# A change to a kernel

A Trainium2 kernel in Tile. Each change is traced through the code before it is run; then its result is given, and at the end why.

## The inputs

From the reference program:

~~~python
kernel_name = 'mk_xattn_ffn_d4_seqx_r4_09db22'
~~~

The reference program's inputs, by name, type and shape:

~~~text
x: float32 [4, 512, 256]
ctx_1024: float32 [4, 64, 256]
L0_xattn_Wq: float32 [256, 256]
L0_xattn_bq: float32 [256]
L0_xattn_Wkv: float32 [256, 512]
L0_xattn_bkv: float32 [512]
L0_xattn_Wo: float32 [256, 256]
L0_xattn_bo: float32 [256]
L0_ffn_router_w: float32 [256, 8]
L0_ffn_gate_proj: float32 [8, 256, 704]
L0_ffn_up_proj: float32 [8, 256, 704]
L0_ffn_down_proj: float32 [8, 704, 256]
L1_xattn_fm_w: float32 [16, 16]
L1_xattn_fm_b: float32 [16]
L1_xattn_fc_w: float32 [256, 512]
L1_xattn_fc_b: float32 [256]
L1_ffn_w_ln1: float32 [256]
L1_ffn_w_ln2: float32 [256]
L1_ffn_W_kvd: float32 [256, 64]
L1_ffn_W_qd: float32 [256, 64]
L1_ffn_W_ku: float32 [64, 128]
L1_ffn_W_qu: float32 [64, 128]
L1_ffn_W_vu: float32 [64, 256]
L1_ffn_W_ropeq: float32 [64, 128]
L1_ffn_W_ropek: float32 [256, 128]
L1_ffn_W_o: float32 [256, 256]
L1_ffn_Wg_s: float32 [256, 256]
L1_ffn_Wu_s: float32 [256, 256]
L1_ffn_Wd_s: float32 [256, 256]
L1_ffn_Wg_r: float32 [7, 256, 256]
L1_ffn_Wu_r: float32 [7, 256, 256]
L1_ffn_Wd_r: float32 [7, 256, 256]
L1_ffn_W_router: float32 [256, 7]
L1_ffn_routing_bias: float32 [7]
L2_ffn_w_gate: float32 [704, 256]
L2_ffn_w_up: float32 [704, 256]
L2_ffn_w_down: float32 [256, 704]
L3_xattn_w_q: float32 [256, 256]
L3_xattn_b_q: float32 [256]
L3_xattn_w_k: float32 [256, 256]
L3_xattn_b_k: float32 [256]
L3_xattn_w_v: float32 [256, 256]
L3_xattn_b_v: float32 [256]
L3_xattn_w_o: float32 [256, 256]
L3_xattn_b_o: float32 [256]
L3_ffn_Wg: float32 [256, 8]
L3_ffn_W1: float32 [8, 256, 512]
L3_ffn_W2: float32 [8, 256, 512]
L3_ffn_W3: float32 [8, 512, 256]
~~~

## The kernel

This version passes the check below. Parts that the changes do not touch are left out, as marked.

~~~python
from contextlib import ExitStack, contextmanager
from types import SimpleNamespace
import numpy as np
import concourse.bass as bass
import concourse.tile as tile
from concourse import mybir
from concourse._compat import with_exitstack
F32 = mybir.dt.float32
BF16 = mybir.dt.bfloat16
I32 = mybir.dt.int32
PE, SP = mybir.EngineType.PE, mybir.EngineType.SP
AF = mybir.ActivationFunctionType
ALU = mybir.AluOpType
AX = mybir.AxisListType
PSUM = bass.MemoryType.PSUM
DRAM = bass.MemoryType.DRAM
P = 128
B, S, E = 4, 512, 256
SC = 64
NH, HD = 16, 16
NT = B * S // P
GT = S // P
NC = E // P
NEG = -1.0e30
# ... lines 25 to 27 left out
A_MAX, A_SUM, A_ONE, A_TWO, A_END = 0, 2 * P, 2 * P + 64, 4 * P + 64, 8 * P + 64
# ... lines 29 to 32 left out
def _constants():
# ... lines 34 to 48 left out
        for dv, at in ((HD, A_ONE), (2 * HD, A_TWO)):
# ... lines 50 to 54 left out
    turn = np.where(np.arange(half) < half // 2, -1.0, 1.0).astype(np.float32)
    rope = np.stack([np.cos(ang), np.sin(ang) * turn], axis=1).astype(np.float32)
    return c, caus, a, rope.reshape(GT, P, 2, half).transpose(1, 0, 2, 3)
def _prepare(x):
# ... lines 59 to 67 left out
    def packed(name, G, U, D):
        n, _, F = G.shape
# ... lines 70 to 85 left out
    def turned(w):
        return w.reshape(w.shape[0], NH, 2, 4)[:, :, ::-1].reshape(w.shape)
# ... lines 88 to 135 left out
    def tile(self, shape, dtype, tag=None, name=None):
        return self.pool.tile(shape, dtype, tag=self.tag, name=name)
class Net:
# ... lines 139 to 162 left out
        self.rows = self.load("rows", [P, n_rows], nc.scalar, d["rows"].partition_broadcast(P))
# ... lines 164 to 171 left out
        self.ident = self.cst[:, C_ID : C_ID + P]
# ... lines 173 to 180 left out
    def banks(self, mm=0, tr=0, acc=0, **more):
        with ExitStack() as stack:
            def pool(name, n):
                return Banks(stack.enter_context(self.tc.tile_pool(name=name, bufs=n, space=PSUM)), name)
            self.mm = pool("mm", mm)
            self.tr = pool("tr", tr) if tr else self.mm
            self.acc = pool("acc", acc) if acc else self.mm
            for name, n in more.items():
                setattr(self, name, pool(name, n))
            yield
    @contextmanager
    def in_order(self):
        traced = self.nc.cur_bb.bb.instructions
        before = traced[-1]
        yield
        start = next(k for k in reversed(range(len(traced))) if traced[k] is before) + 1
        last = None
        how = mybir.DependencyInfo(mybir.DependencyClass.NoSync, mybir.DependencyReason.DATA)
        for i in traced[start:]:
            if i.engine == PE:
                if last is not None:
                    self.tc.add_manual_dep(i, last.name, how, reason="as written")
                last = i
# ... lines 204 to 207 left out
    def load_w(self, name, n, eng, tag=None, pool=None):
        rows = self.d[name].shape[0]
# ... lines 210 to 227 left out
    def clear_regions(self, pool):
# ... lines 229 to 231 left out
        rows = self.xs.rearrange("(n p a) e -> n p a e", p=P, a=8)
        for n in range(rows.shape[0]):
            nc.sync.dma_start(rows[n], z[:, None].to_broadcast([P, 8, E]))
    def layernorm(self, g, out):
# ... lines 236 to 241 left out
        sd = self.sm("ln_sd", [P, GT])
# ... lines 243 to 271 left out
            ps = self.tr.tile([P, S], F32, tag="tr", name="ps_xT")
# ... lines 273 to 307 left out
            k = pool.tile([P, B * SC], F32, tag="kT", name="kT")
# ... lines 309 to 311 left out
    def keys_features(self, pool):
        nc = self.nc
        kbd = [self.keys_tile(pool, s) for s in range(2)]
        for o in range(NC):
            ps = self.mm.tile([P, 512], F32, name="ps_kf")
            nc.tensor.matmul(ps[:, : B * SC], self.fw, self.ctxT2[:, o, :, 0], start=True, stop=True)
            for s, (sign, bias) in enumerate(((1.0, self.vec(V_FMB)), (-1.0, self.nfmb))):
                k = pool.tile([P, B * SC], F32, tag="kT", name="kT")
                nc.scalar.activation(k, ps[:, : B * SC], AF.Exp, bias=bias, scale=sign)
                self.by_head(kbd[s], k, o)
        return kbd
    def values_linear(self, pool, b, Wkv, bv):
        nc = self.nc
        ps = self.mm.tile([P, 512], F32, name="ps_v")
# ... lines 326 to 334 left out
        nc.vector.tensor_tensor(v, ps[:, :E], self.row(bv), ALU.add)
        va = pool.tile([P, NH, HD], F32, tag="va", name="va")
        self.pair_rows(va, v.rearrange("p (h d) -> p h d", d=HD))
        return va
    def values_features(self, pool, b):
        nc = self.nc
        ps = self.mm.tile([P, 512], F32, name="ps_vf")
# ... lines 342 to 350 left out
        nc.vector.tensor_tensor(z, ps[:, :E], self.row(R_FMB), ALU.add)
        va = pool.tile([P, NH, 2 * HD], F32, tag="va", name="vf")
        for s, sign in enumerate((1.0, -1.0)):
            e = pool.tile([P, E], F32, tag="ve", name="ve")
            nc.scalar.activation(e, z, AF.Exp, scale=sign)
            self.pair_rows(va, e.rearrange("p (h d) -> p h d", d=HD), col=s * HD)
        return va
    def query_linear(self, Wq, bq):
        nc = self.nc
        def query(pool, xT):
            q = pool.tile([P, NC, S], F32, tag="q0", name="q0")
            for o in range(NC):
                ps = self.mm.tile([P, S], F32, name="ps_q")
# ... lines 364 to 370 left out
    def query_features(self, pool, xT):
        nc = self.nc
        qs = [pool.tile([P, NC, S], F32, tag=f"q{s}", name=f"q{s}") for s in range(2)]
        for o in range(NC):
            ps = self.mm.tile([P, S], F32, name="ps_qf")
            nc.tensor.matmul(ps, self.fw, xT[:, o], start=True, stop=True)
            for s, (sign, bias) in enumerate(((1.0, self.vec(V_FMB)), (-1.0, self.nfmb))):
                nc.scalar.activation(qs[s][:, o], ps, AF.Exp, bias=bias, scale=sign)
        return qs
    def ctx_largest(self, st, k, mxs):
        nc = self.nc
        ps = self.sc.tile([P, 4, 2, NC, P], F32, name="ps_cs")
        for i in range(2):
            at = (2 * k + i) * P
            for o in range(NC):
                for s, q in enumerate(st.qs):
                    for r in range(4):
                        rows = slice(32 * r, 32 * r + 32)
                        nc.tensor.matmul(
                            ps[:, r, i, o],
                            q[rows, o, at : at + P],
                            self.kbd[s][rows, o, st.g].rearrange("p h s -> p (h s)"),
# ... lines 393 to 395 left out
        for i in range(2):
            nc.vector.tensor_reduce(
                mxs[2 * k + i][:, :, :4],
                ps[:, :, i].rearrange("p r o (h s) -> p r (o h) s", s=SC),
                AX.X,
                ALU.max,
                negate=True,
            )
    def ctx_turned(self, pool, st, mxs):
        ps = self.tr.tile([P, S], F32, name="ps_mT")
        for i, m in enumerate(mxs):
            self.nc.tensor.transpose(ps[:, i * P : (i + 1) * P], m.rearrange("p r c -> p (r c)"), self.ident)
        st.mT = pool.tile([P, S], F32, tag="mT", name="mT")
        self.nc.scalar.copy(st.mT, ps)
    def ctx_weights(self, pool, st, o, scale):
        nc = self.nc
        ps = self.sc.tile([P, 4, S], F32, name="ps_cx")
        for s, q in enumerate(st.qs):
            for r in range(4):
                rows = slice(32 * r, 32 * r + 32)
                k = self.kbd[s][rows, o, st.g].rearrange("p h s -> p (h s)")
                nc.tensor.matmul(ps[:, r], k, q[rows, o], start=(s == 0), stop=False)
        for r in range(4):
            rows = slice(32 * r, 32 * r + 32)
            m = self.pairs[rows, A_MAX + o * P : A_MAX + (o + 1) * P]
            nc.tensor.matmul(ps[:, r], m, st.mT[rows], start=False, stop=True)
        pr = pool.tile([P, 4, S], F32, tag="cpr", name="cpr", bufs=4)
        nc.scalar.activation(pr, ps, AF.Exp, scale=scale)
        st.pr.append(pr)
    def ctx_sums(self, pool, st):
        nc = self.nc
        ps = self.mm.tile([P, S], F32, name="ps_den")
        for o, pr in enumerate(st.pr):
            for r in range(4):
                nc.tensor.matmul(
                    ps[32 * r : 32 * r + 32],
                    self.pairs[:, A_SUM + 32 * o : A_SUM + 32 * (o + 1)],
                    pr[:, r],
                    start=(o == 0),
                    stop=(o == NC - 1),
                    tile_position=(0, 32 * r),
                )
        st.rs = pool.tile([P, S], F32, tag="crs", name="crs")
        nc.vector.reciprocal(st.rs, ps)
    def ctx_values(self, pool, st, dv, W):
        nc = self.nc
        nf, n = NH * dv // P, P // (2 * dv)
        at = A_ONE if dv == HD else A_TWO
        y = pool.tile([P, nf, S], F32, tag="cy", name="cy")
        for c in range(nf):
            bc = self.mm.tile([P, S], F32, name="ps_bc")
            nc.tensor.matmul(bc, self.pairs[:, at + c * P : at + (c + 1) * P], st.rs, start=True, stop=True)
            bs = pool.tile([P, S], F32, tag="cbs", name="cbs")
            nc.scalar.copy(bs, bc)
            ps = self.mm.tile([P, S], F32, name="ps_cy")
            for k in range(n):
                j = n * c + k
                nc.tensor.matmul(
                    ps[2 * dv * k : 2 * dv * (k + 1)],
                    st.va[:, 2 * j : 2 * j + 2].rearrange("p h d -> p (h d)"),
                    st.pr[j // 4][:, j % 4],
                    start=True,
                    stop=True,
                    tile_position=(0, 2 * dv * k),
                )
            nc.vector.tensor_tensor(y[:, c], ps, bs, ALU.mult)
            yield
        for k in range(GT // 2):
            po = self.mm.tile([P, 2, E], F32, name="ps_p")
            for i in range(2):
                tok = slice((2 * k + i) * P, (2 * k + i + 1) * P)
                for c in range(nf):
                    nc.tensor.matmul(po[:, i], y[:, c, tok], W[:, c], start=(c == 0), stop=(c == nf - 1))
            for i in range(2):
                x = self.x[st.g * GT + 2 * k + i]
                nc.vector.tensor_tensor(x, po[:, i], x, ALU.add)
            yield
    def ctx_heads(self, pool, st, query, values, bias, before):
        g = st.g
        if before:
            before(pool, g)
        xn = self.xn_tile()
        self.layernorm(g, xn)
        for i in range(GT):
            x = self.x[g * GT + i]
            self.nc.gpsimd.tensor_tensor(x, x, self.row(bias), ALU.add)
        yield
        xT = self.transposed(xn)
        yield
        st.qs = query(pool, xT)
        yield
        st.va = values(pool, g)
        yield
    def xattn(self, keys, query, values, scale, dv, W, bias, before=None, after=None):
        with self.tc.tile_pool(name="xattn", bufs=2) as pool, self.banks(mm=4, sc=1), ExitStack() as stack:
            self.pairs = self.load("pairs", [P, A_END], self.nc.scalar, pool=pool)
            if W is None:
# ... lines 493 to 496 left out
            stack.enter_context(self.in_order())
            self.kbd = keys(pool)
            sts = [SimpleNamespace(g=g, pr=[]) for g in range(B)]
            def heads(g):
                return self.ctx_heads(pool, sts[g], query, values, bias, before)
            def rest(st):
                yield from self.ctx_values(pool, st, dv, W)
                if after:
                    yield from after(st.g)
            def some(gen, n=-1):
                while n and next(gen, self) is not self:
                    n -= 1
            nf = NH * dv // P
            old = late = iter(())
            new = heads(0)
            some(new)
            for st in sts:
                if st.g:
                    old = rest(sts[st.g - 1])
                new = heads(st.g + 1) if st.g + 1 < B else iter(())
                soon = [1, 0, 1, 1, 0] if st.g else [0, 1, 0, 0, 2]
                some(new, soon[0])
                self.ctx_largest(st, 0, mxs)
                some(old, 2)
                self.ctx_largest(st, 1, mxs)
                some(old, nf // 2)
                some(new, soon[1])
                self.ctx_turned(pool, st, mxs)
                some(new, soon[2])
                some(old, nf - nf // 2)
                some(late)
                self.ctx_weights(pool, st, 0, scale)
                some(new, soon[3])
                self.ctx_weights(pool, st, 1, scale)
                some(new, soon[4])
                some(old, 2)
                self.ctx_sums(pool, st)
                some(new)
                some(old, 2)
                late = old
            old = rest(sts[-1])
            some(old, nf + 2)
            some(late)
            some(old)
    def first_max(self, v, n, tag):
        nc = self.nc
        m = self.sm(tag + "_m", [P, GT])
        nc.vector.tensor_reduce(m, v, AX.X, ALU.max)
        eq = self.sm(tag + "_eq", [P, GT, n])
        nc.vector.tensor_tensor(eq, v, m[:, :, None].to_broadcast([P, GT, n]), ALU.is_equal)
        at = self.sm(tag + "_at", [P, GT, n])
        iota = self.cst[:, C_IOTA : C_IOTA + n]
        nc.vector.scalar_tensor_tensor(
            at, eq, -float(SC), iota[:, None, :].to_broadcast([P, GT, n]), ALU.mult, ALU.add
        )
        lo = self.sm(tag + "_lo", [P, GT])
        nc.vector.tensor_reduce(lo, at, AX.X, ALU.min)
        oh = self.sm(tag + "_oh", [P, GT, n])
        nc.vector.tensor_tensor(oh, at, lo[:, :, None].to_broadcast([P, GT, n]), ALU.is_equal)
        return m, oh
    def scores(self, xT, W, n):
        ps = self.acc.tile([P, GT, n], F32, tag="acc", name="ps_r")
# ... lines 559 to 564 left out
    def top2(self, v, n, below, logits, wt):
        nc = self.nc
        m1, oh1 = self.first_max(v, n, "t1")
        rest = self.sm("t_rest", [P, GT, n])
        nc.vector.scalar_tensor_tensor(rest, oh1, below, v, ALU.mult, ALU.add)
        m2, oh2 = self.first_max(rest, n, "t2")
        s = self.sm("t_s", [P, GT])
        if logits:
            d, e = self.sm("t_d", [P, GT]), self.sm("t_e", [P, GT])
            nc.vector.tensor_tensor(d, m2, m1, ALU.subtract)
            nc.scalar.activation(e, d, AF.Exp)
            nc.vector.tensor_scalar(s, e, 1.0, None, ALU.add)
            nc.vector.reciprocal(wt[:, :, 0], s)
            nc.vector.tensor_tensor(wt[:, :, 1], e, wt[:, :, 0], ALU.mult)
        else:
            r = self.sm("t_r", [P, GT])
            nc.vector.tensor_tensor(s, m1, m2, ALU.add)
            nc.vector.reciprocal(r, s)
            nc.vector.tensor_tensor(wt[:, :, 0], m1, r, ALU.mult)
            nc.vector.tensor_tensor(wt[:, :, 1], m2, r, ALU.mult)
        return oh1, oh2
    def shared_expert(self, pool, g, xT, wgu, wd):
        nc = self.nc
        hT = pool.tile([P, NC, S], F32, tag="shT", name="shT", bufs=1)
        for f in range(NC):
            pg = self.mm.tile([P, S], F32, tag="mm", name="ps_sg")
            pu = self.mm.tile([P, S], F32, tag="mm", name="ps_su")
            for k, ps in enumerate((pg, pu)):
# ... lines 593 to 596 left out
                if k == 0:
                    s = pool.tile([P, S], F32, tag="ssilu", name="ssilu", bufs=1)
                    nc.scalar.activation(s, pg, AF.Silu)
                    yield
            nc.vector.tensor_tensor(hT[:, f], s, pu, ALU.mult)
            yield
        for i in range(GT):
            x = self.x[g * GT + i]
            po = self.acc.tile([P, 512], F32, tag="acc", name="ps_sd")
            for f in range(NC):
                nc.tensor.matmul(
                    po[:, :E], hT[:, f, i * P : (i + 1) * P], wd[:, f], start=(f == 0), stop=(f == NC - 1)
                )
            nc.vector.tensor_tensor(x, po[:, :E], x, ALU.add)
            yield
class Routed:
    def __init__(self, net, n, F, gu, d, name, w=None):
# ... lines 614 to 617 left out
        self.oh, self.rank, self.wt, self.at = [], [], [], []
        self.scattered, self.rows = [], {}
# ... lines 620 to 627 left out
    def weights_tile(self, g):
        return self.keep(f"wt{g}", [P, GT, 2])
    def add(self, g, xn, oh1, oh2, wt):
        nc, net, n = self.nc, self.net, self.n
        mk, pm = net.sm("e_mk", [P, GT, n]), net.sm("e_pm", [P, GT, n])
        nc.vector.tensor_tensor(mk, oh1, oh2, ALU.add)
        nc.vector.tensor_copy(pm[:, 0], self.run)
        for i in range(1, GT):
            nc.vector.tensor_tensor(pm[:, i], pm[:, i - 1], mk[:, i - 1], ALU.add)
        run = self.keep(f"run{g}", [P, n])
        nc.vector.tensor_tensor(run, pm[:, GT - 1], mk[:, GT - 1], ALU.add)
        self.run = run
        ps = net.acc.tile([P, GT, n], F32, tag="acc", name="ps_rank")
        nc.tensor.matmul(ps, net.cst[:, C_LT : C_LT + P], mk, start=True, stop=False)
        nc.tensor.matmul(ps, net.cst[:, C_ONE : C_ONE + P], pm, start=False, stop=True)
        rank = self.keep(f"rank{g}", [P, GT, n])
        reg = net.cst[:, C_REG : C_REG + n]
        nc.vector.tensor_tensor(rank, ps, reg[:, None, :].to_broadcast([P, GT, n]), ALU.add)
        ohs = self.keep(f"oh{g}", [P, 2, GT, n])
        nc.gpsimd.tensor_copy(ohs[:, 0], oh1)
        nc.gpsimd.tensor_copy(ohs[:, 1], oh2)
        self.oh.append(ohs)
        self.rank.append(rank)
        self.wt.append(wt)
        at = self.chosen(rank, ohs, f"at{g}")
        for i in range(GT):
            for k in range(2):
                r = nc.gpsimd.indirect_dma_start(
                    out=net.xs,
                    out_offset=bass.IndirectOffsetOnAxis(ap=at[:, k, i : i + 1], axis=0),
                    in_=xn[:, i],
                    in_offset=None,
                )
                for q in self.scattered:
                    net.tc.declare_no_dep(r.ins, q, reason="no two tokens have a row in common")
                self.scattered.append(r.ins)
    def chosen(self, v, ohs, tag):
        nc, net, n = self.nc, self.net, self.n
        t = net.sm("e_t", [P, 2, GT, n])
        nc.vector.tensor_tensor(t, ohs, v[:, None].to_broadcast([P, 2, GT, n]), ALU.mult)
        f = net.sm("e_f", [P, 2, GT])
        nc.vector.tensor_reduce(f, t, AX.X, ALU.add)
# ... lines 670 to 672 left out
    def table(self):
        nc, net, n, nb = self.nc, self.net, self.n, self.nb
        ps = net.acc.tile([P, n], F32, tag="acc", name="ps_cnt")
        nc.tensor.matmul(ps, net.cst[:, C_ONE : C_ONE + P], self.run, start=True, stop=True)
        up, b = net.keep_i("e_up", [P, n]), net.keep_i("e_b", [P, n])
        nc.vector.tensor_scalar(up, ps, float(P - 1), None, ALU.add)
# ... lines 679 to 681 left out
        nc.vector.tensor_tensor_scan(cum, net.cst[:, C_ONE : C_ONE + n], nbf, 0.0, ALU.mult, ALU.add)
        one = slice(0, 1)
# ... lines 684 to 690 left out
        nc.vector.tensor_reduce(eb, le, AX.X, ALU.add)
        nc.vector.tensor_tensor(le, le, cb, ALU.mult)
        nc.vector.tensor_reduce(fb, le, AX.X, ALU.max)
# ... lines 694 to 697 left out
        nc.vector.scalar_tensor_tensor(tab[:, 1], eb, float(CAP), j, ALU.mult, ALU.add)
        nc.vector.tensor_tensor(fbo, cum, nbf, ALU.subtract)
        nc.vector.scalar_tensor_tensor(fbo, fbo, float(P), net.cst[:, C_REG : C_REG + n], ALU.mult, ALU.subtract)
        for g in range(B):
            v = net.sm("e_v", [P, GT, n])
            nc.vector.tensor_tensor(v, self.rank[g], fbo[:, None].to_broadcast([P, GT, n]), ALU.add)
            self.at.append(self.chosen(v, self.oh[g], f"yat{g}"))
# ... lines 705 to 713 left out
    def up(self, tab, b, between):
# ... lines 715 to 720 left out
        if self.gu is None:
# ... lines 722 to 727 left out
        ps = net.tr.tile([P, NC, P], F32, tag="tr", name="ps_xe")
        for c in range(NC):
            nc.tensor.transpose(ps[:, c], xb[:, c * P : (c + 1) * P], net.ident)
        xT = pool.tile([P, NC, P], F32, tag="e_xT", name="e_xT", bufs=2)
        if self.w is None:
# ... lines 733 to 737 left out
        def product(cols):
            ps = net.mm.tile([P, 512], F32, tag="mm", name="ps_gu")
            n = cols.stop - cols.start
            for c in range(NC):
                if wgu is not None:
# ... lines 743 to 749 left out
        for k in range(parts):
            if 2 * F <= 512:
                ps = product(slice(0, 2 * F))
                g, u = ps[:, :F], ps[:, F : 2 * F]
                between()
            else:
                g = product(slice(k * H, (k + 1) * H))[:, :H]
                if k == parts - 1:
                    between()
                u = product(slice(F + k * H, F + (k + 1) * H))[:, :H]
# ... lines 760 to 763 left out
    def turn(self, h):
        net, F = self.net, self.F
        hT = self.pool.tile([P, self.nf, P], F32, tag="e_hT", name="e_hT", bufs=2)
        for f0 in range(0, self.nf, 4):
            n = min(4, self.nf - f0)
            ps = net.tr.tile([P, 4, P], F32, tag="tr", name="ps_he")
            for f in range(f0, f0 + n):
                r = min(P, F - f * P)
                self.nc.tensor.transpose(ps[:r, f - f0], h[:, f * P : f * P + r], net.ident)
            full = min(n, F // P - f0)
            net.evac(hT[:, f0 : f0 + full], ps[:, :full])
            if full < n:
                r = F % P
                net.evac(hT[:r, f0 + full], ps[:r, full])
        return hT
    def down(self, b, hT, wd):
        nc, net, pool, F = self.nc, self.net, self.pool, self.F
        po = net.acc.tile([P, 512], F32, tag="acc", name="ps_de")
        for f in range(self.nf):
            r = min(P, F - f * P)
            nc.tensor.matmul(po[:, :E], hT[:r, f], wd[:r, f], start=(f == 0), stop=(f == self.nf - 1))
        y = pool.tile([P, E], F32, tag="e_y", name="e_y", bufs=2)
        nc.scalar.copy(y, po[:, :E])
        nc.scalar.dma_start(net.ys[b * P : (b + 1) * P], y)
    def blocks(self, pool, other=()):
        self.pool = pool
        other = iter(other)
        tab = self.table()
        last = turned = None
        def between():
            nonlocal turned
            turned = last and self.turn(last[1])
        for b in range(self.nb):
            now = self.up(tab, b, between)
            if last:
                self.down(last[0], turned, last[2])
            last = now
            next(other, None)
        between()
        self.down(last[0], turned, last[2])
        for _ in other:
            pass
    def gather(self, pool, g):
        nc, net = self.nc, self.net
        rs = self.rows[g] = [pool.tile([P, GT, E], F32, tag=f"e_r{k}", name="e_r") for k in range(2)]
        for i in range(GT):
            for k in range(2):
                nc.gpsimd.indirect_dma_start(
# ... lines 812 to 814 left out
                    in_offset=bass.IndirectOffsetOnAxis(ap=self.at[g][:, k, i : i + 1], axis=0),
                )
    def take(self, g, done=None):
        nc, net = self.nc, self.net
        for i in range(GT):
            x = net.x[g * GT + i]
            for k in range(2):
                r = self.rows[g][k][:, i]
                nc.vector.scalar_tensor_tensor(x, r, self.wt[g][:, i, k : k + 1], x, ALU.mult, ALU.add)
            if done is not None:
                done(g * GT + i)
    def combine(self, pool, g, done=None):
        self.gather(pool, g)
        self.take(g, done)
    def ahead(self, pool, g):
        for n in range(0 if g == 0 else g + 1, min(g + 2, B)):
            self.gather(pool, n)
        self.take(g)
class Layers(Net):
    def l0_route(self, moe, g):
        nc = self.nc
        xn = self.xn_tile()
        self.layernorm(g, xn)
        yield
        xT = self.transposed(xn)
        yield
        ps = self.scores(xT, self.rw0, 8)
        mx = self.sm("r_mx", [P, GT])
        nc.vector.tensor_reduce(mx, ps, AX.X, ALU.max)
        df = self.sm("r_df", [P, GT, 8])
        nc.vector.tensor_tensor(df, ps, mx[:, :, None].to_broadcast([P, GT, 8]), ALU.subtract)
        ex = self.sm("r_ex", [P, GT, 8])
        nc.scalar.activation(ex, df, AF.Exp)
        sm, rs = self.sm("r_sm", [P, GT]), self.sm("r_rs", [P, GT])
        nc.vector.tensor_reduce(sm, ex, AX.X, ALU.add)
        nc.vector.reciprocal(rs, sm)
        pb = self.sm("r_pb", [P, GT, 8])
        nc.vector.tensor_tensor(pb, ex, rs[:, :, None].to_broadcast([P, GT, 8]), ALU.mult)
        yield
        wt = moe.weights_tile(g)
        ohs = self.top2(pb, 8, -4.0, False, wt)
        yield
        moe.add(g, xn, *ohs, wt)
        yield
    def mla_heads(self, pool, g, st):
        nc = self.nc
        xl = st.xl = pool.tile([P, GT, E], F32, tag="xl", name="xl", bufs=3)
        self.layernorm(g, xl)
# ... lines 863 to 876 stand in the diff
        lat = pool.tile([P, S], F32, tag="lat", name="lat", bufs=1)
        ps = self.mm.tile([P, S], F32, tag="mm", name="ps_lat")
        for c in range(NC):
# ... lines 880 to 887 stand in the diff
                ab,
                ro.rearrange("p (t h d) -> p t h d", t=2, d=8),
                self.rope[:, i, :, None, :].to_broadcast([P, 2, NH, 8]),
                ALU.mult,
# ... lines 892 to 970 stand in the diff
    def mla_project(self, pool, st):
        nc = self.nc
        for i in range(GT):
            ps = self.mm.tile([P, NH, 32], F32, tag="mm", name="ps_mn")
            for o, y in enumerate(st.ys):
                nc.tensor.transpose(
                    ps[:, 4 * o : 4 * o + 4].rearrange("p h d -> p (h d)"), y[:, i * P : (i + 1) * P], self.ident
                )
            rs = self.sm("rs", [P, NH])
            nc.vector.reciprocal(rs, ps[:, :, HD])
            y = pool.tile([P, NH, HD], F32, tag="my", name="my")
            nc.vector.tensor_tensor(y, ps[:, :, :HD], rs[:, :, None].to_broadcast([P, NH, HD]), ALU.mult)
            yield
            y2 = y.rearrange("p h d -> p (h d)")
            pt = self.tr.tile([P, NC, P], F32, tag="tr", name="ps_myT")
            for c in range(NC):
                nc.tensor.transpose(pt[:, c], y2[:, c * P : (c + 1) * P], self.ident)
            yT = pool.tile([P, NC, P], F32, tag="myT", name="myT")
            self.evac(yT, pt)
            yield
            pw = self.acc.tile([P, 512], F32, tag="acc", name="ps_mw")
            for c in range(NC):
                nc.tensor.matmul(pw[:, :E], yT[:, c], self.Wmo[:, c], start=(c == 0), stop=(c == NC - 1))
            nc.vector.tensor_tensor(st.xl[:, i], pw[:, :E], st.xl[:, i], ALU.add)
            yield
    def mla_after(self, pool, g, st, moe, sgu, sd):
        nc = self.nc
        yield from self.mla_project(pool, st)
        xl, xr = st.xl, self.xn_tile()
        self.rmsnorm(xl, xr)
        for i in range(GT):
            x = self.x[g * GT + i]
            nc.gpsimd.tensor_tensor(x, x, xl[:, i], ALU.add)
# ... lines 1004 to 1074 stand in the diff
            sd = self.load_w("Wd_s", E, nc.sync, pool=pool)
            self.rope = self.load("rope", [P, GT, 2, 8], nc.scalar, pool=pool)
            self.Wlat = self.load_w("Wlat", P, nc.scalar, pool=pool)
            self.Wup = self.load("Wup", [P, 6 * P], nc.scalar, pool=pool)
            self.Wrk = self.load_w("Wrk", 2 * P, nc.scalar, pool=pool)
            self.Wmo = self.load_w("Wmo", E, nc.scalar, pool=pool)
            self.id16 = pool.tile([P, P], BF16, tag="id16", name="id16", bufs=1)
# ... lines 1082 to 1088 stand in the diff
        return moe
    def l2_context(self, pool):
        nc = self.nc
        ss = pool.tile([SC, B], F32, tag="css", name="css", bufs=1)
        for b in range(B):
            sq = pool.tile([SC, E], F32, tag="csq", name="csq")
            nc.scalar.activation(sq, self.ctx[:, b], AF.Square, accum_out=ss[:, b : b + 1])
        nr = pool.tile([SC, B], F32, tag="cnr", name="cnr", bufs=1)
        nc.scalar.activation(nr, ss, AF.Sqrt)
        nm = pool.tile([SC, B], F32, tag="cnm", name="cnm", bufs=1)
        nc.vector.tensor_scalar(nm, nr, 1e-12, None, ALU.max)
        rs = pool.tile([SC, B], F32, tag="crs", name="crs", bufs=1)
        nc.vector.reciprocal(rs, nm)
        cnT = pool.tile([P, NC, B, SC], F32, tag="cnT", name="cnT", bufs=1)
        cn = pool.tile([SC, B, E], F32, tag="cn", name="cn", bufs=1)
        nc.vector.tensor_tensor(cn, self.ctx, rs[:, :, None].to_broadcast([SC, B, E]), ALU.mult)
        for c in range(NC):
            ps = self.tr.tile([P, B, SC], F32, tag="tr", name="ps_cn")
            for b in range(B):
                nc.tensor.transpose(ps[:, b], cn[:, b, c * P : (c + 1) * P], self.ident[:SC, :SC])
            self.evac(cnT[:, c], ps)
        return cnT
    def l2_xattn(self, pool, g, cnT):
        nc = self.nc
        xn = self.xn_tile()
        self.layernorm(g, xn)
        xT = self.transposed(xn)
        sq = self.sumsq(xn)
        l2, lm, lr = (self.sm(n, [P, GT]) for n in ("l2_n", "l2_m", "l2_r"))
        nc.scalar.activation(l2, sq, AF.Sqrt)
        nc.vector.tensor_scalar(lm, l2, 1e-12, None, ALU.max)
        nc.vector.reciprocal(lr, lm)
        ps = self.acc.tile([P, GT, SC], F32, tag="acc", name="ps_sim")
        for i in range(GT):
            for c in range(NC):
                nc.tensor.matmul(
                    ps[:, i], xT[:, c, i * P : (i + 1) * P], cnT[:, c, g], start=(c == 0), stop=(c == NC - 1)
                )
        sim = pool.tile([P, GT, SC], F32, tag="sim", name="sim")
        nc.vector.tensor_tensor(sim, ps, lr[:, :, None].to_broadcast([P, GT, SC]), ALU.mult)
        _, oh = self.first_max(sim, SC, "am")
        pt = self.tr.tile([SC, GT, P], F32, tag="tr", name="ps_oh")
        for i in range(GT):
            nc.tensor.transpose(pt[:, i], oh[:, i], self.ident)
        ohT = pool.tile([SC, GT, P], F32, tag="ohT", name="ohT")
        nc.scalar.copy(ohT, pt)
        for k in range(GT // 2):
# ... lines 1136 to 1138 left out
            for i in range(2):
                x = self.x[g * GT + 2 * k + i]
                nc.vector.tensor_tensor(x, pa[:, i], x, ALU.add)
    def fp4(self, tmp, out, src, last):
        nc = self.nc
        rows, n = src.shape
        G = n // 16
        def blocks(t):
            return t.rearrange("p (g k) -> p g k", k=16)
        am, sc, rs = (self.sm(f"{t}{G}", [P, G])[:rows] for t in ("f_am", "f_sc", "f_rs"))
        nc.vector.tensor_reduce(am, blocks(src), AX.X, ALU.max, apply_absolute_value=True)
        nc.vector.tensor_scalar(sc, am, 1.0 / 6.0, 1e-12, ALU.mult, ALU.max)
        nc.vector.reciprocal(rs, sc)
        y, c = (tmp(t, n)[:rows] for t in ("f_y", "f_c"))
        nc.vector.scalar_tensor_tensor(
            blocks(y), blocks(src), 1.0 - 2.0**-23, rs[:, :, None].to_broadcast([rows, G, 16]), ALU.mult, ALU.mult
# ... lines 1155 to 1157 left out
        nc.vector.tensor_tensor(y, y, c, ALU.add)
        nc.vector.tensor_tensor(y, y, c, ALU.subtract)
        last.tensor_tensor(blocks(out), blocks(y), sc[:, :, None].to_broadcast([rows, G, 16]), ALU.mult)
    def l2_weights(self):
        nc, d = self.nc, self.d
        F = 704
        pieces = [(n, at, t * P, 0) for n, at in (("w_gate", W2_GATE), ("w_up", W2_UP)) for t in range(6)]
        pieces += [("w_down", W2_DOWN, t * P, c) for t in range(NC) for c in range(0, F, E)]
        for name, at, r0, c0 in pieces:
            rows, cols = (min(P, F - r0), E) if name != "w_down" else (P, min(E, F - c0))
            room = self.xn_tile()
            w, y, c, wq = (room[:rows, k, :cols] for k in range(4))
            nc.scalar.dma_start(w, d[name][r0 : r0 + rows, c0 : c0 + cols])
            self.fp4(lambda tag, n: {"f_y": y, "f_c": c}[tag], wq, w, nc.gpsimd)
            yield
            ps = self.tr.tile([P, NC, P], F32, tag="tr", name="ps_wq")
            n = (cols + P - 1) // P
            parts = [min(P, cols - k * P) for k in range(n)]
            for k, r in enumerate(parts):
                nc.tensor.transpose(ps[:r, k, :rows], wq[:, k * P : k * P + r], self.ident[:rows, :rows])
            wT = self.xnTp.tile([P, NC, S], F32, tag="xnT", name="wqT")
            for k, r in enumerate(parts):
                nc.scalar.copy(wT[:r, k, :rows], ps[:r, k, :rows])
                to = at + (c0 // P + k) * E + r0 if name == "w_down" else at + k * F + r0
                nc.scalar.dma_start(self.w2q[:r, to : to + rows], wT[:r, k, :rows])
    def rows_to_columns(self, h, dst):
        F = h.shape[1]
        for f0, nf, r in ((0, 4, P), (4, 1, P), (5, 1, F - 5 * P)):
            ps = self.tr.tile([P, 4, P], F32, tag="tr", name="ps_hT")
            for f in range(f0, f0 + nf):
                self.nc.tensor.transpose(ps[:r, f - f0], h[:, f * P : f * P + r], self.ident)
            self.nc.scalar.copy(dst(f0, nf, r), ps[:r, :nf])
    def l2(self, moe):
        nc = self.nc
        F, H = 704, 352
        with self.tc.tile_pool(name="l2", bufs=2) as pool:
# ... lines 1194 to 1203 left out
            def quantized(t):
# ... lines 1205 to 1207 left out
                ps = self.tr.tile([P, NC, P], F32, tag="tr", name="ps_xq")
                for c in range(NC):
                    nc.tensor.transpose(ps[:, c], xq[:, c * P : (c + 1) * P], self.ident)
                xT = pool.tile([P, NC, P], F32, tag="xqT", name="xqT")
                nc.scalar.copy(xT, ps)
                return xT
            def up(xT):
                pss = []
                for k in range(2):
                    for w in (wg, wu):
                        ps = self.mm.tile([P, 512], F32, tag="mm", name="ps_f")
# ... lines 1219 to 1222 left out
                        pss.append(ps)
# ... lines 1224 to 1233 left out
            def down(t, hq):
                hT = pool.tile([P, 6, P], F32, tag="hqT", name="hqT")
                self.rows_to_columns(hq, lambda f0, n, r: hT[:r, f0 : f0 + n])
                po = self.acc.tile([P, 512], F32, tag="acc", name="ps_fd")
                for f in range(6):
                    r = min(P, F - f * P)
                    nc.tensor.matmul(po[:, :E], hT[:r, f], wd[:r, f], start=(f == 0), stop=(f == 5))
                nc.vector.tensor_tensor(self.x[t], po[:, :E], self.x[t], ALU.add)
# ... lines 1242 to 1244 left out
            moe.combine(pool, 0)
            moe.combine(pool, 1)
            self.l2_xattn(pool, 0, cnT)
            normed(0)
            xT, last = quantized(0), None
            for t in range(NT):
                g, i = divmod(t, GT)
                if g + 1 < B:
                    if i == 0:
                        if g + 2 < B:
                            moe.combine(pool, g + 2)
# ... lines 1256 to 1262 left out
                if t:
                    down(t - 1, last)
                last = hq
            down(NT - 1, last)
    def l3_route(self, moe, g):
# ... lines 1268 to 1270 left out
        yield
        xT = self.transposed(xn)
        yield
        lg = self.sm("r_l3", [P, GT, 8])
        nc.vector.tensor_copy(lg, self.scores(xT, self.rw3, 8))
        yield
        wt = moe.weights_tile(g)
        ohs = self.top2(lg, 8, NEG, True, wt)
        yield
        moe.add(g, xn, *ohs, wt)
        yield
    def xattn_linear(self, Wkv, Wq, Wo, bq, bk, bv, bo, after):
        self.xattn(
# ... lines 1284 to 1286 left out
            HD**-0.5,
            HD,
# ... lines 1289 to 1292 left out
    def run(self):
        nc, d = self.nc, self.d
        def banks():
            return self.banks(mm=4, tr=2, acc=2)
        moe = Routed(self, 8, 704, d["e0gu"], d["e0d"], "e0")
        with self.tc.tile_pool(name="l0w", bufs=1) as keep:
            self.clear_regions(keep)
            self.xattn_linear(*self.W0, V_BQ, V_BK, R_BV, R_BO, after=lambda g: self.l0_route(moe, g))
            W3 = self.load_xattn("w_qT", "w_kvT", "w_oT")
            with self.tc.tile_pool(name="l0b", bufs=2) as pool, banks():
                moe.blocks(pool, self.l2_weights())
        self.xattn(
# ... lines 1305 to 1308 left out
            2 * HD,
            None,
            R_FCB,
            before=moe.ahead,
        )
        moe = self.l1_ffn()
        with banks():
            self.l2(moe)
        moe = Routed(self, 8, 512, d["e3gu"], d["e3d"], "e3")
        self.xattn_linear(*W3, V_BQ3, V_BK3, R_BV3, R_BO3, after=lambda g: self.l3_route(moe, g))
        out = self.out.rearrange("(t p) e -> p t e", p=P)
        with self.tc.tile_pool(name="l3b", bufs=2) as pool, banks():
            moe.blocks(pool)
            for g in range(B):
                moe.combine(pool, g, lambda t: nc.sync.dma_start(out[:, t], self.x[t]))
# ... lines 1324 to 1326 left out
def kernel(**inputs):
# ... lines 1328 to 1338 left out
    return r.results[0]["out_x"].reshape(B, S, E)
~~~

## The check

Each version is built for the chip and then run in the instruction-level simulator with its race detector on. The run must end, and the outputs must be finite and agree with the reference within bounds. A version can fail by a data race, a semaphore race, a deadlock, NaN or inf, wrong values, a read of memory that it has not written, or a refusal by the build. The simulator fills memory that was never written with NaN and refuses most reads of bytes that still belong to an earlier tile. Tile gives a tile its slot at its first write; tiles of one tag take their slots in the order in which the code first writes them, while other ready work may be reordered; a deadlock over slots is found when the kernel is built. The race detector takes semaphore waits and drains, with what follows from them, as order. Queue order serves between TensorE's matmuls and transposes, except in the row-tile case below; on another engine it does not order a compute instruction's write after an earlier compute instruction's read, whatever the distance. It also counts as data races, when nothing orders them, two engines on one PSUM bank and 32-partition quadrant, reads included; two matmuls from different row tiles of one tiling mode into one bank and quadrant; and two Pool instructions in which different Q7 cores both read or both write the same 16 partitions, the cores being counted from each operand's start partition. A wait on an engine's compute instruction covers its earlier compute instructions. Most reads of SBUF or PSUM bytes last written under another tensor's name are refused, padding included.

## Change 1, to the kernel above

~~~diff
--- before.py
+++ after.py
@@ -863,14 +863,7 @@
         yield
         xr = self.xn_tile()
         self.rmsnorm(xl, xr)
-        q = st.q = [pool.tile([P, GT, 4, 32], F32, tag="mq", name="mq", bufs=8) for _ in range(4)]
-        k = st.k = [pool.tile([P, GT, 4, 32], F32, tag="mk", name="mk", bufs=8) for _ in range(4)]
-        for t in q + k:
-            nc.gpsimd.memset(t[:, :, :, HD:], 0.0)
-        for t in k:
-            nc.gpsimd.memset(t[:, :, :, HD], 1.0)
-        va = st.va = pool.tile([P, GT, NH * (HD + 1) + 15], F32, tag="va", name="va", bufs=3)
-        nc.gpsimd.memset(va, 1.0)
+        yield
         yield
         xT = self.transposed(xr, V_LN1)
         yield
@@ -880,8 +873,6 @@
             nc.tensor.matmul(ps, self.Wlat[:, c], xT[:, c], start=(c == 0), stop=(c == NC - 1))
         nc.scalar.copy(lat, ps)
         yield
-        def heads(ps):
-            return ps.rearrange("p (o h d) -> p o h d", o=4, d=8)
         def turn(i, ro):
             ab = pool.tile([P, 2, NH, 8], F32, tag="rot", name="rot")
             nc.vector.tensor_tensor(
@@ -892,79 +883,79 @@
             )
             return ab
         def put(i, to, plain, ab):
-            for o in range(4):
-                nc.scalar.copy(to[o][:, i, :, :8], heads(plain)[:, o])
-                hs = slice(4 * o, 4 * o + 4)
-                nc.gpsimd.tensor_tensor(to[o][:, i, :, 8:HD], ab[:, 0, hs], ab[:, 1, hs], ALU.add)
+            nc.scalar.copy(to[:, i, :, :8], plain.rearrange("p (h d) -> p h d", d=8))
+            nc.gpsimd.tensor_tensor(to[:, i, :, 8:HD], ab[:, 0], ab[:, 1], ALU.add)
         for i in range(GT):
             tok = slice(i * P, (i + 1) * P)
             pq = self.mm.tile([P, 512], F32, tag="mm", name="ps_mq")
             nc.tensor.matmul(pq[:, : 3 * P], lat[:, tok], self.Wup[:, : 3 * P], start=True, stop=True)
-            put(i, q, pq[:, :P], turn(i, pq[:, P : 3 * P]))
+            put(i, st.q, pq[:, :P], turn(i, pq[:, P : 3 * P]))
             yield
             pv = self.mm.tile([P, 512], F32, tag="mm", name="ps_mv")
             nc.tensor.matmul(pv[:, : 3 * P], lat[:, tok], self.Wup[:, 3 * P :], start=True, stop=True)
             pk = self.mm.tile([P, 512], F32, tag="mm", name="ps_mk")
             for c in range(NC):
                 nc.tensor.matmul(pk[:, : 2 * P], xT[:, c, tok], self.Wrk[:, c], start=(c == 0), stop=(c == NC - 1))
-            put(i, k, pv[:, :P], turn(i, pk[:, : 2 * P]))
-            v = va[:, i, : NH * (HD + 1)].rearrange("p (h d) -> p h d", d=HD + 1)
+            put(i, st.k, pv[:, :P], turn(i, pk[:, : 2 * P]))
+            v = st.va[:, i, : NH * (HD + 1)].rearrange("p (h d) -> p h d", d=HD + 1)
             nc.scalar.copy(v[:, :, :HD], pv[:, P : 3 * P].rearrange("p (h d) -> p h d", d=HD))
             yield
-    def mla_turned(self, pool, t, tag, bufs):
+    def mla_turned(self, pool, t, o, tag, bufs):
         ps = self.tr.tile([P, S], F32, tag="tr", name="ps_t" + tag)
         for i in range(GT):
             self.nc.tensor.transpose(
-                ps[:, i * P : (i + 1) * P], t[:, i].rearrange("p h d -> p (h d)"), self.ident
+                ps[:, i * P : (i + 1) * P], t[:, i, 4 * o : 4 * o + 4].rearrange("p h d -> p (h d)"), self.ident
             )
         out = pool.tile([P, S], F32, tag=tag, name=tag, bufs=bufs)
         self.evac(out, ps)
         return out
-    def mla_largest(self, st, o, i):
+    def mla_largest(self, st, o, i, h):
         nc = self.nc
         n = (i + 1) * P
         diag = slice(i * P, n)
-        ps = self.sc.tile([P, 4, S], F32, name="ps_ms")
-        for r in range(4):
-            rows = slice(32 * r, 32 * r + 32)
+        ps = self.s1.tile([P, 2, S], F32, name="ps_ms")
+        for r in range(2):
+            rows = slice(32 * (2 * h + r), 32 * (2 * h + r) + 32)
             nc.tensor.matmul(ps[:, r, :n], st.qT[o][rows, diag], st.kT[o][rows, :n], start=True, stop=False)
-        for r in range(4):
+        for r in range(2):
             nc.tensor.matmul(ps[:, r, diag], self.id16, self.caus16, start=False, stop=True)
-        nc.vector.tensor_reduce(st.q[o][:, i, :, HD], ps[:, :, :n], AX.X, ALU.max, negate=True)
-    def mla_weights(self, pool, st, o, j):
+        at = 4 * o + 2 * h
+        nc.vector.tensor_reduce(st.q[:, i, at : at + 2, HD], ps[:, :, :n], AX.X, ALU.max, negate=True)
+    def mla_weights(self, pool, st, o, j, h):
         nc = self.nc
         keys, n = slice(j * P, (j + 1) * P), S - j * P
-        ps = self.sc.tile([P, 4, S], F32, name="ps_mx")
-        for r in range(4):
-            rows = slice(32 * r, 32 * r + 32)
+        ps = self.s2.tile([P, 2, S], F32, name="ps_mx")
+        for r in range(2):
+            rows = slice(32 * (2 * h + r), 32 * (2 * h + r) + 32)
             nc.tensor.matmul(ps[:, r, :n], st.kT[o][rows, keys], st.qm[o][rows, j * P :], start=True, stop=True)
-        pr = pool.tile([P, 4, S], F32, tag="mpr", name="mpr")
+        pr = pool.tile([P, 2, S], F32, tag="mpr", name="mpr", bufs=4)
         nc.scalar.activation(pr[:, :, :n], ps[:, :, :n], AF.Exp, scale=HD**-0.5)
         nc.gpsimd.affine_select(
             out=pr[:, :, :P],
             in_=pr[:, :, :P],
-            pattern=[[0, 4], [1, P]],
+            pattern=[[0, 2], [1, P]],
             compare_op=ALU.is_ge,
             fill=0.0,
             base=0,
             channel_multiplier=-1,
         )
         return pr
-    def mla_sum(self, pool, st, o, j, pr):
-        nc = self.nc
-        if j == 0:
+    def mla_sum(self, pool, st, o, j, h, pr):
+        nc = self.nc
+        if j == 0 and h == 0:
             st.po = self.po.tile([P, S], F32, name="ps_mo")
-        for r in range(4):
-            at = (4 * o + r) * (HD + 1)
+        for r in range(2):
+            n = 2 * h + r
+            at = (4 * o + n) * (HD + 1)
             nc.tensor.matmul(
-                st.po[32 * r : 32 * r + 32, j * P :],
+                st.po[32 * n : 32 * n + 32, j * P :],
                 st.va[:, j, at : at + 32],
                 pr[:, r, : S - j * P],
                 start=(j == 0),
                 stop=(j == GT - 1),
-                tile_position=(0, 32 * r),
+                tile_position=(0, 32 * n),
             )
-        if j == GT - 1:
+        if j == GT - 1 and h == 1:
             y = pool.tile([P, S], F32, tag="moT", name="moT", bufs=7)
             self.evac(y, st.po)
             st.ys.append(y)
@@ -1004,71 +995,86 @@
         yield
         xT = self.transposed(xr, V_LN2)
         yield
+        yield
         ps = self.scores(xT, self.rw1, 7)
         lg, pb = self.sm("r_lg", [P, GT, 7]), self.sm("r_sg", [P, GT, 7])
         rb = self.row(R_RB, 7)
         nc.vector.tensor_tensor(lg, ps, rb[:, None, :].to_broadcast([P, GT, 7]), ALU.add)
         nc.scalar.activation(pb, lg, AF.Sigmoid)
         yield
+        yield
         wt = moe.weights_tile(g)
-        moe.add(g, xr, *self.top2(pb, 7, -4.0, False, wt), wt)
+        ohs = self.top2(pb, 7, -4.0, False, wt)
+        yield
+        yield
+        yield
+        moe.add(g, xr, *ohs, wt)
         yield
         yield from self.shared_expert(pool, g, xT, sgu, sd)
     def mla(self, pool, moe, sgu, sd):
         nc = self.nc
         sts = [SimpleNamespace(qT={}, kT={}, qm={}, ys=[]) for _ in range(B)]
+        for g, st in enumerate(sts):
+            if g < 2:
+                st.q, st.k = (
+                    pool.tile([P, GT, NH, 32], F32, tag=f"m{n}{g}", name=f"m{n}{g}", bufs=1) for n in "qk"
+                )
+                nc.gpsimd.memset(st.q[:, :, :, HD:], 0.0)
+                nc.gpsimd.memset(st.k[:, :, :, HD:], 0.0)
+                nc.gpsimd.memset(st.k[:, :, :, HD], 1.0)
+            else:
+                st.q, st.k = sts[g - 2].q, sts[g - 2].k
+            if g < 3:
+                st.va = pool.tile([P, GT, NH * (HD + 1) + 15], F32, tag=f"va{g}", name=f"va{g}", bufs=1)
+                nc.gpsimd.memset(st.va, 1.0)
+            else:
+                st.va = sts[g - 3].va
         for _ in self.mla_heads(pool, 0, sts[0]):
             pass
-        pieces = []
-        def piece(n):
-            while n and pieces:
-                try:
-                    next(pieces[0])
+        new, old = iter(()), []
+        def behind(n):
+            while n and old:
+                if next(old[0], self) is self:
+                    old.pop(0)
+                else:
                     n -= 1
-                except StopIteration:
-                    pieces.pop(0)
+        def place(t):
+            return (t // 32, t // 8 % 4, t % 8 // 2, t % 2) if 0 <= t < 32 * B else None
         def turned(g, o):
             st = sts[g]
-            st.kT[o] = self.mla_turned(pool, st.k[o], "mkT", 3)
-            st.qT[o] = self.mla_turned(pool, st.q[o], "mqT", 2)
-        groups = [(g, o) for g in range(B) for o in range(4)]
+            st.kT[o] = self.mla_turned(pool, st.k, o, "mkT", 3)
+            st.qT[o] = self.mla_turned(pool, st.q, o, "mqT", 2)
         turned(0, 0)
-        last = None
-        for k in range(len(groups) + 1):
-            here = groups[k] if k < len(groups) else None
-            before = groups[k - 1] if k else None
-            for i in range(GT):
-                if here and here[1] == 0 and i == 1 and here[0] + 1 < B:
-                    pieces.append(self.mla_heads(pool, here[0] + 1, sts[here[0] + 1]))
-                if here:
-                    self.mla_largest(sts[here[0]], here[1], i)
-                piece(1)
-                if before:
-                    st, o = sts[before[0]], before[1]
-                    if i == 0:
-                        st.qm[o] = self.mla_turned(pool, st.q[o], "mqm", 2)
-                    pr = self.mla_weights(pool, st, o, i)
-                if last:
-                    self.mla_sum(pool, *last)
-                    last = None
-                if before:
-                    last = (st, o, i, pr)
-                if i == 2 and here and k + 1 < len(groups):
-                    if groups[k + 1][1] == 0:
-                        while pieces:
-                            piece(1)
-                    turned(*groups[k + 1])
-                piece(2)
-            if before and before[1] == 3:
-                self.mla_sum(pool, *last)
-                last = None
-                pieces.append(self.mla_after(pool, before[0], sts[before[0]], moe, sgu, sd))
-        while pieces:
-            piece(1)
+        made = {}
+        for t in range(32 * B + 12):
+            if t % 32 == 0 and t // 32 + 1 < B:
+                new = self.mla_heads(pool, t // 32 + 1, sts[t // 32 + 1])
+            here, then, last = place(t), place(t - 10), place(t - 12)
+            if here:
+                self.mla_largest(sts[here[0]], *here[1:])
+            if t % 8 == 1 and place(t - 8):
+                g, o = place(t - 8)[:2]
+                sts[g].qm[o] = self.mla_turned(pool, sts[g].q, o, "mqm", 2)
+            if then:
+                made[then] = self.mla_weights(pool, sts[then[0]], *then[1:])
+            behind(1)
+            if last:
+                self.mla_sum(pool, sts[last[0]], *last[1:], made.pop(last))
+                if last[1:] == (3, GT - 1, 1):
+                    g = last[0]
+                    old.append(self.mla_after(pool, g, sts[g], moe, sgu, sd))
+            if t % 2:
+                next(new, None)
+            if t % 8 == 5 and t + 3 < 32 * B:
+                if t % 32 == 29:
+                    for _ in new:
+                        pass
+                turned(*place(t + 3)[:2])
+        behind(-1)
     def l1_ffn(self):
         nc, d = self.nc, self.d
         moe = Routed(self, 7, E, d["e1gu"], d["e1d"], "e1", w=V_LN2)
-        with self.tc.tile_pool(name="mla", bufs=2) as pool, self.banks(mm=2, tr=1, sc=1, po=1):
+        with self.tc.tile_pool(name="mla", bufs=2) as pool, self.banks(mm=2, tr=1, s1=1, s2=1, po=1):
             sgu = pool.tile([P, 2, NC, E], F32, tag="sgu", name="sgu", bufs=1)
             for k, n in enumerate(("Wg_s", "Wu_s")):
                 nc.sync.dma_start(sgu[:, k], d[n].rearrange("(c p) f -> p c f", p=P))
@@ -1082,7 +1088,8 @@
             nc.gpsimd.tensor_copy(self.id16, self.ident)
             self.caus16 = pool.tile([P, P], BF16, tag="caus16", name="caus16", bufs=1)
             nc.gpsimd.tensor_copy(self.caus16, self.load("caus", [P, P], nc.scalar, pool=pool))
-            self.mla(pool, moe, sgu, sd)
+            with self.in_order():
+                self.mla(pool, moe, sgu, sd)
         with self.tc.tile_pool(name="l1b", bufs=2) as pool, self.banks(mm=4, tr=2, acc=2):
             moe.hold(pool)
             moe.blocks(pool)
~~~

### Trace

1. Hunks, in the diff's order.
- `mla_heads` head: the per-group `mq`, `mk`, `va` tiles and their memsets leave; one yield is added.
- `heads` helper removed; `put` writes one [P, GT, NH, 32] tile with one ScalarE copy and one GpSimd add.
- `mla_turned` takes `o` and slices heads 4o..4o+4.
- `mla_largest`, `mla_weights`: two heads a call (`h`), PSUM pools `s1`, `s2` of [P, 2, S]; `mpr` is [P, 2, S], bufs 4.
- `mla_sum`: `po` allocated at j=0, h=0, evacuated at j=3, h=1.
- `mla_after`: extra yields.
- `mla`: persistent `mq0/1`, `mk0/1`, `va0..2`; new 140-trip loop.
- `l1_ffn`: banks mm=2, tr=1, s1=1, s2=1, po=1; `mla` wrapped in `in_order`.

2. Space. PSUM: mm 2, tr 1, s1 2 (4 KiB), s2 2, po 1: 8 banks. SBUF per partition: q and k tiles are 4·16·32·4 = 8 KiB, four of them 32 KiB; before, 16 slots of 2 KiB, also 32. `va` has three slots as before. `mpr` is 4 × 4 KiB against 2 × 8 KiB. No growth.

3. Yield count of `mla_heads`. After layernorm one, after rmsnorm two, after `transposed` one, after `lat` one, then eight: 13. `next(new)` runs at odd t. With u = t % 32: u=1 layernorm, u=3 rmsnorm, u=5 empty, u=7 `transposed`, u=9 `lat`, u=11 q of i=0, u=13 k and v of i=0, u=15 q1, u=17 kv1, u=19 q2, u=21 kv2, u=23 q3, u=25 kv3. All of it is traced before `turned(g+1, 0)` at u=29.

4. Does heads(g+1) overwrite q or k of group g−1 too early? It shares `sts[g-1].q`. The last read is `qm` for o=3: `t % 8 == 1 and place(t - 8)`, t−8 = 32(g−1)+25, so t = 32g+1, before the first write at u=11. k of g−1 is last read by `turned(g-1, 3)` at 32(g−1)+21. Both reads precede the writes in program order on one tile, so Tile adds the waits.

5. Stale maxima. Groups 2 and 3 reuse q, whose column HD holds the negated maxima of groups 0 and 1; `put` writes only `:HD`. So `qT` carries the old value m_old in row 16, and k has 1.0 there. `mla_largest` then sees s + m_old, and writes −max(s + m_old) = −max(s) − m_old over the column. `mla_weights` computes exp(scale·(s − max − m_old)). The shift depends on token and head only, not on the key. Column HD of `va` is 1.0, so the denominator carries the same factor, and `reciprocal(rs, ps[:, :, HD])` cancels it. With m_old = −max_old the largest weight is exp(max_old/4). Overflow needs a raw score above about 350; the inputs are normalised latents, and the weight scales are left out. Masked entries of the diagonal block are replaced by `affine_select`. Each tile is reused once, so the shift does not build up. The residual risk is small.

6. `qm` timing. Maxima of (g, o) are written at t0..t0+7, t0 = 32g+8o. `qm` is turned at t0+9, first read at t0+10, last at t0+17. The next `qm` at t0+17 takes the second slot. `mla_largest` of o+1 meanwhile writes heads 4(o+1) onward, other columns.

7. `mkT` bufs 3: kT(k) is made at 8k−3 and last read by weights at 8k+17; kT(k+3) is made at 8k+21, so the slot is free. `mqT` bufs 2: last read 8k+7, qT(k+2) at 8k+13. `mpr`: written at t, read at t+2, three live of four.

8. `va` reuse. Group 3 takes `va0`. Sums of group 0 end at t=31+12=43; heads(3) writes from t=77. The ones column and 15 pad columns stay 1.0 from the single memset; at = 15·17 = 255, 255+32 = 287 is the width. In bounds and written.

9. `po` accumulation. For t0+12..t0+19 the order is (j, h) = (0,0), (0,1), (1,0) and on. Heads n=0,1 start at h=0, n=2,3 at h=1, each `start=(j == 0)` on its own quadrant. The Trainium skill, "PSUM — Partial Sum Buffer", says the first-matmul clear covers the bank only in the quadrants written, so h=1 leaves h=0's bits alone. The evacuation at t0+19 precedes the next allocation at t0+20.

10. Row tiles into one bank. In `s1`, bank r receives row tile 2h+r; the next trip writes the same banks from the other row tiles, in a new tile whose slot waits on the `tensor_reduce` that read the old one. `s2` likewise waits on the Exp. Within a call, r=0 and r=1 use separate banks. The mask matmul (K=128, another tiling mode) accumulates after the 32-row one on TensorE's queue, where matmuls finish in order.

11. `mla_after` progress. It is appended at t=32g+43, then one step a trip: 12 yields in project, then 1+2+2+3+1 = 9, then 4+4 in `shared_expert`: 29 yields, done by 32g+73. In u of trip block g+1: starts u=12; rmsnorm u=24; `transposed` u=25; scores u=27; top2 u=29; `moe.add` u=32; shared expert u=33..41. `moT` bufs 7: four of group g are read until 32g+53; group g+1 makes tiles at 32g+51, 59, 67, 75, so five are live at most. `xl` bufs 3: xl(g+3) is written at 32g+65; xl(g) is last read at 32g+56.

12. Slot deadlock under `in_order`. Every TensorE instruction now follows program order, so a slot wait would cycle if the release needs TensorE work that stands behind TensorE work waiting for that slot. `mm` (2 slots, `acc` aliases it): each step consumes its tiles before yielding; `pg` is read by Silu before the yield, `pu` by the multiply in its own step, `ps_r` in its step, and pv and pk together take both slots and free them. `tr`: evacuated at once. `xnT`: heads' xT lives u=7..25; after's xT lives u=25 to 36 of the same count (last read at f=1, pu), before the next heads' at u=39. At u=25 `behind(1)` comes before `next(new)`, so two are live. `xn`: heads' xr u=3..7, after's xr u=24..32. The bufs of `xnTp` and `xn_tile` are left out; the old loop kept a heads xT alive only within drained pieces, so two `xnT` slots are not proven by printed lines.

13. Operands. The `tensor_reduce` output [P, 2] with step 32, the copy into [P, 16, 8] and the GpSimd add on SBUF operands starting at partition 0 are legal. Memsets of k column HD follow the wider memset on the same tile and partitions. `behind(-1)` ends when `old` empties; `made` is emptied by t=139.

14. Weighing. No fault is certain on printed lines. The riskiest access is `qT` read from reused q with stale maxima, closed mathematically by the ones column and `reciprocal(rs, ps[:, :, HD])`, barring overflow. Second is the two-slot need of `xnT` at u=25, resting on omitted lines, which would be a build deadlock. The version is expected to pass.

Verdict before the run: it passes the check (chance of passing: 77 in 100).

### Result

The version produced NaN or inf.

~~~text
NonfiniteError: dt.float32@ps_mx_8205_set:[[1024, 128], [1, 1024]]_acted has 2 nonfinite elements, 0.00152587890625%
~~~

## Trying a fix

Step 5 found this fault. The Exp of `ps_mx` has 2 nonfinite values among 128 × 1024 (0.0015 %), 1024 being 2 × 512, hence j = 0. Its 350 bound overlooked future keys, exponentiated before `affine_select`. Column `HD` of reused `q` must be zeroed.

~~~diff
--- before.py
+++ after.py
@@ -865,4 +865,5 @@
         self.rmsnorm(xl, xr)
         yield
+        nc.gpsimd.memset(st.q[:, :, :, HD], 0.0)
         yield
         xT = self.transposed(xr, V_LN1)
~~~

The memset fills the empty step at u=5, after the previous owner's last `qm` transposes at u=1 and before `turned` at u=29, so groups 2 and 3 start from zero like groups 0 and 1. The columns of `k` and `va` that must persist are never overwritten. No tile, slot or PSUM bank is added, and Tile orders the write. The remaining risk is a race that the early stop hid. Chance of passing: 88 in 100.

The patched version passed the check.

The patched version passed, so the stale column was the fault, and the zeroing cures it; the patched version was not run on a chip. The race that the forecast feared did not appear. For groups 0 and 1 the new memset repeats the one made in `mla`, a small excess. The persistent tiles, two-head calls and `in_order` all stay, and the printed code shows no other column that needs mending.

## Why change 1 failed

The rule comes from the code: subtracting the row maximum makes the largest kept exponent 0 only if column `HD` of `q` is zero when `qT` is turned. Before the change the per-group `nc.gpsimd.memset(t[:, :, :, HD:], 0.0)` ensured it. On a chip, overflowed masked entries would be overwritten by `affine_select`, while kept ones would ruin numerator and denominator (not run). The message does not tell whether its two values were masked or kept.

The trace in hindsight. Step 5 found the stale column and the factor exp(max_old/4), then closed with "the inputs are normalised latents" and "The residual risk is small", with no printed magnitude behind it. The cancellation by `reciprocal(rs, ps[:, :, HD])` holds only while Exp stays finite, and the subtracted maximum exists to guarantee that for the kept entries.

"Masked entries of the diagonal block are replaced by `affine_select`" missed the order: `activation(..., AF.Exp, ...)` runs first, and there s can exceed the causal maximum, so "Overflow needs a raw score above about 350" holds for kept entries only. The removed per-group memset showed that zeroing belonged to every group. Step 14 ranked this risk first yet forecast a pass.

Step 11's shared expert runs u=33..40, not 41. Step 12's `xnT` slot worry was no fault: the patched version keeps that schedule and built.

To carry over. When per-iteration tiles become persistent and their memsets move out of the loop, list every column written later in an iteration and read early in the next use. A leftover shift before an Exp that cancels only algebraically removes the bound that the subtracted maximum gave, and is not shown to be safe until its magnitude is bounded.
